# A change to a kernel

A Trainium2 kernel in raw Bass. Each change is traced through the code before it is run; then its result is given, and at the end why.

## The inputs

From the reference program:

~~~python
kernel_name = 'mk_flamingo_gated_d2_seqx_r8_b286d2'
~~~

The reference program's inputs, by name, type and shape:

~~~text
x: float32 [4, 256, 128]
ctx_512: float32 [4, 512, 64]
g_xattn: float32 [2]
g_ffn: float32 [2]
L0_xattn_Wk: float32 [128, 128]
L0_xattn_bk: float32 [128]
L0_xattn_Wq: float32 [128, 128]
L0_xattn_bq: float32 [128]
L0_xattn_Wv: float32 [128, 128]
L0_xattn_bv: float32 [128]
L0_xattn_Wck: float32 [64, 128]
L0_xattn_bck: float32 [128]
L0_xattn_Wcq: float32 [128, 128]
L0_xattn_bcq: float32 [128]
L0_xattn_Wcv: float32 [64, 128]
L0_xattn_bcv: float32 [128]
L0_xattn_Wp: float32 [128, 128]
L0_xattn_bp: float32 [128]
L0_ffn_gate_w: float32 [8, 128]
L0_ffn_wi_gate: float32 [8, 512, 128]
L0_ffn_wi_up: float32 [8, 512, 128]
L0_ffn_wo: float32 [8, 128, 512]
L1_xattn_Wq: float32 [128, 128]
L1_xattn_bq: float32 [128]
L1_xattn_Wk: float32 [64, 128]
L1_xattn_bk: float32 [128]
L1_xattn_Wv: float32 [64, 128]
L1_xattn_bv: float32 [128]
L1_ffn_Wg: float32 [8, 128]
L1_ffn_bg: float32 [8]
L1_ffn_w1: float32 [8, 256, 128]
L1_ffn_w2: float32 [8, 128, 128]
~~~

## The kernel

This version passes the check below. Parts that the changes do not touch are left out, as marked.

~~~python
from contextlib import ExitStack
import concourse.bass as bass
from concourse import mybir
F32 = mybir.dt.float32
BF16 = mybir.dt.bfloat16
U32 = mybir.dt.uint32
ALU = mybir.AluOpType
ACT = mybir.ActivationFunctionType
AX = mybir.AxisListType
P = 128
BANK = 512
EPS = 1e-5
# ... lines 13 to 17 left out
def flamingo_gated_kernel(nc, a, out):
    B, S, D = a["x"].shape
    SC, DC = a["ctx_512"].shape[1:]
    H = 16
    HD = D // H
    SCALE = float(HD) ** -0.5
    NT = B * S // P
    QT = S // P
    NC = B * SC // P
    CT = SC // P
    TOK = B * S
# ... lines 29 to 32 left out
    assert D == P and QT == 2 and CT == 4 and NF1 == 1 and NF0 == 4 and E == 8 and HD == 8
    PAIR, PAR = H // 2, 2
    NPROD = len(Q_PART)
    GROUP = 64 // HD
    M_ROW = NPROD
    QW = 2 * S
    KW = S + SC
    XW = QW + KW
    HA = HD + 1
    QUAD = 4
    ZW = 4 * (D + 1)
    NPT = 2 * 3 * QUAD
    P_BATCHES = 3
    S2_BANK, S2_RING = 4, 3
    ctx = ExitStack()
    with ctx:
        def sb(name, shape, dt=F32):
            return ctx.enter_context(nc.sbuf_tensor(name, shape, dt))
        def sem(name):
            return ctx.enter_context(nc.semaphore(name))
# ... lines 53 to 98 left out
        v_aug = sb("v_aug", [P, NT + NC, H, HA])
        N_P_PARTS = P_BATCHES * 3 * XW // (2 * BANK)
        N_P_MORE = NPT - 2 * (2 * XW // BANK) - N_P_PARTS
        p_more = sb("p_more", [P, N_P_MORE * BANK])
        p_slots = [x.rearrange("p (s n) -> p s n", n=BANK)[:, i, :]
# ... lines 104 to 108 left out
        ot_sb = sb("ot_sb", [P, BANK])
        nmax = sb("nmax", [P, 2, QT, PAR, PAIR // 2, 2])
        nmax_r = sb("nmax_r", [P, QT * PAR, PAIR])
        nmax_p = sb("nmax_p", [P, 2, QT * PAR, 3, PAIR], BF16)
        nmax_t = sb("nmax_t", [2 * PAR * 3 * PAIR // 2, 2, S], BF16)
        o_sb = sb("o_sb", [P, 2, 2 * QT, QUAD, HA])
        o_rec = sb("o_rec", [P, 2, 2 * QT, QUAD])
        o_n = sb("o_n", [P, 2, 2 * QT, QUAD, HD])
        y_sb, y_t = h_sb, h_t
# ... lines 118 to 140 left out
        assert 0 < ST_ROWS[2] <= P and SLOTS % 64 == 0
# ... lines 142 to 171 left out
        psum = ctx.enter_context(nc.psum_tensor("psum", [P, 8 * BANK], F32))
        def bank(i, n=1):
            return psum[:, i * BANK:(i + n) * BANK]
# ... lines 175 to 186 left out
        rstd_in = [sem(f"rstd_in{i}") for i in range(4)]
        h_in = [sem(f"h_in{i}") for i in range(4)]
        job_done = sem("job_done")
        job_act = sem("job_act")
        high_act = sem("high_act")
        rest_in = sem("rest_in")
        mid_in = sem("mid_in")
        parts_in = sem("parts_in")
        early_in = sem("early_in")
        self_in = sem("self_in")
        cat_in = [sem(f"cat_in{n}") for n in range(B)]
        s1_full = sem("s1_full")
        s1_free = sem("s1_free")
        split_in = sem("split_in")
        mrow_in = [sem(f"mrow_in{n}") for n in range(2 * B)]
        s2_full = sem("s2_full")
        p_in = sem("p_in")
        masked = sem("masked")
        pv_done = sem("pv_done")
# ... lines 206 to 211 stand in the diff
        yt_full = sem("yt_full")
        yt_act = sem("yt_act")
        yt_dve = sem("yt_dve")
        gw_full = sem("gw_full")
        gw_in = sem("gw_in")
        proj_full = sem("proj_full")
        x1_in = sem("x1_in")
        x3_in = sem("x3_in")
        x4_in = sem("x4_in")
        ht_full = [sem(f"ht_full{i}") for i in range(4)]
        ht_act = [sem(f"ht_act{i}") for i in range(4)]
        ht_dve = [sem(f"ht_dve{i}") for i in range(4)]
        lg_full = [sem(f"lg_full{i}") for i in range(2)]
        gap_in = [sem(f"gap_in{i}") for i in range(2)]
        e_gap_in = [sem(f"e_gap_in{i}") for i in range(2)]
        pick_in = sem("pick_in")
        zeroed = sem("zeroed")
        put_in = sem("put_in")
        back_in = sem("back_in")
# ... lines 231 to 262 left out
            def link(ins):
                count[0] += 1
                ins.then_inc(s, 1)
                eng.wait_ge(s, count[0])
            return link
        assert NC // 4 == B
# ... lines 269 to 285 left out
        def units_of(part):
            first = PP * (part % 2)
            u = [("cross", part, t, pair) for t in range(QT) for pair in range(first, first + PP)]
            u += [("late", part, 1, g) for g in range(first // 2, (first + PP) // 2)]
            return u + [("early", part, 0, first // 4)]
        TURN_LAG = 2
        N1 = len(units_of(0))
        pass1 = []
        for n in range(NPART):
# ... lines 295 to 297 left out
            pass1 += u
        pass1.append(("turn", NPART - 1))
        turn_at = {u[1]: i for i, u in enumerate(pass1) if u[0] == "turn"}
        split_after = {b: max(i for i, u in enumerate(pass1) if u[0] != "turn" and u[1] == b)
                       for b in range(NPART)}
        LEAD = N1 + 7
        def pass1_before(step):
            return min(len(pass1), LEAD + -(-step * (N1 + 1) // (3 * PP)))
        NHEAD = B * H
        def q_cols(kind):
            return kind * S
        def k_cols(kind):
            return kind * S
        NHT = TOK // BANK
        TPH = BANK // P
# ... lines 313 to 319 left out
        O_BANK = 7
        TAKE_AT = 0
# ... lines 322 to 330 left out
        HALF_AFTER = 1
        DN_BANK = [6, 7, 1, 0]
        def taken_after(i):
            return 0 if i < WEIGH_AFTER else min(i, 2 * (i - WEIGH_AFTER) + 1)
        LG_BANK = [6, 0]
        def every(cat, b, r):
            return cat[r:P:GROUP, b]
        def lay_out_q(b):
            for r in range(NPROD):
                yield every(qcat, b, r), parts[:, b, Q_PART[r], 0:QW]
        def lay_out_k(b, first, end):
            for r in range(NPROD):
                yield every(kcat, b, r)[:, :, first:end], parts[:, b, K_PART[r], QW + first:QW + end]
        SPLIT_DVE = 2
        def wait_laid(eng, b):
            eng.wait_ge(cat_in[b], 16 * 2 * NPROD)
            if b == 0:
                eng.wait_ge(self_in, 16 * NPROD)
        NG = NHEAD // QUAD
# ... lines 350 to 363 stand in the diff
            return 6 * (head // 2) + 2 * part + head % 2
        @block.sync
        def _(sp):
            x_in, c_in = a["x"].rearrange("b (t p) d -> p (b t) d", p=P), a["ctx_512"].rearrange("b (t p) d -> p (b t) d", p=P)
            sp.dma_start(x_sb[:, 0:QT, :], x_in[:, 0:QT, :]).then_inc(in_x[0], 16)
            sp.dma_start(c_sb[:, 0:CT, :], c_in[:, 0:CT, :]).then_inc(in_ctx[0], 16)
            for w, name in ((w_q, "Wq"), (w_cq, "Wcq"), (w_k, "Wk")):
                sp.dma_start(w[:, :], a["L0_xattn_" + name]).then_inc(in_wq, 16)
            sp.dma_start(x_sb[:, QT:NT, :], x_in[:, QT:NT, :]).then_inc(in_x[1], 16)
            sp.dma_start(c_sb[:, CT:NC, :], c_in[:, CT:NC, :]).then_inc(in_ctx[1], 16)
            def pad(b):
                for r in (M_ROW, M_ROW + 1):
                    sp.dma_start(every(kcat, b, r), ones_b[:, :]).then_inc(pad_in[b], 16)
                    sp.dma_start(every(qcat, b, r), zeros[:, 0:QW // 2].bitcast(BF16)).then_inc(pad_in[b], 16)
            def lay_out_batch(b):
                sp.wait_ge(parts_in, b + 1)
                for q, k in zip(lay_out_q(b), lay_out_k(b, 0, KW)):
                    for dst, src in (q, k):
                        sp.dma_start(dst, src).then_inc(cat_in[b], 16)
# ... lines 383 to 385 left out
            for dst, src in lay_out_k(0, S, KW):
# ... lines 387 to 391 left out
            for dst, src in lay_out_k(0, 0, S):
# ... lines 393 to 397 left out
            def load_late():
# ... lines 399 to 404 left out
                load(b1_row[:, :], a["L1_xattn_bq"].unsqueeze(0))
                for w, n in ((w1_k, "k"), (w1_v, "v")):
                    load(w[0:DC, :], a["L1_xattn_W" + n])
                    load(w[DC:DC + 1, :], a["L1_xattn_b" + n].unsqueeze(0))
                assert count[0] == N_IN_LATE, count[0]
# ... lines 410 to 415 left out
            for n in range(NPART):
                sp.wait_ge(s1_free, turn_at[n] + 1)
# ... lines 418 to 429 left out
                if n in (2, 3):
                    for rows, w in zero_rows[n - 2:n - 1]:
                        n_each = rows.shape[0] * rows.shape[1] // P // w
                        sp.dma_start(rows.rearrange("r d -> (r d)").rearrange("(p m w) -> p m w", p=P, w=w),
                                     zeros[:, 0:w].unsqueeze(1).to_broadcast([P, n_each, w])).then_inc(zeroed, 16)
                if n == 4:
                    sp.wait_ge(s2_full, 3 * H * 2)
# ... lines 437 to 447 left out
            for e in range(E):
# ... lines 449 to 454 left out
                if e == E - 1:
# ... lines 456 to 458 left out
                    for s in range(NHT):
                        half = slice(s * TPH, (s + 1) * TPH)
# ... lines 461 to 463 left out
            for s in range(NHT):
                sp.wait_ge(x4_in, s + 1)
                sp.dma_start(out_v[:, s * TPH:(s + 1) * TPH, :], x_sb[:, s * TPH:(s + 1) * TPH, :]).then_inc(stored, 16)
            sp.wait_ge(stored, 16 * NHT)
        @block.gpsimd
        def _(pool):
# ... lines 470 to 481 left out
            def rstd_group(i, first, end):
                tiles = slice(first, end)
                pool.wait_ge(stats_in[i], end)
                link(pool.tensor_scalar(ln_rstd[:, tiles], ln_mv[:, tiles, 1], EPS, None, ALU.add))
# ... lines 486 to 510 left out
            link(pool.tensor_scalar(rank_off[:, :], rank_off[:, :], CAPACITY - 0.5, float(TOK), ALU.is_ge, ALU.mult))
            const(pool.tensor_scalar(rank_off[:, :], rank_off[:, :], -1.0, None, ALU.add))
            for k in range(2):
                const(pool.memset(slot_base[:, k, :], float(k * CAPACITY - 1)))
            const(pool.memset(v_aug[:, :, :, HD:HA], 1.0))
# ... lines 516 to 524 left out
            def normalise(n):
                pool.wait_ge(rec_in, n + 1)
                link(pool.tensor_tensor(o_n[:, n % 2].rearrange("p k h d -> p (k h) d"),
                                        o_sb[:, n % 2].rearrange("p k h d -> p (k h) d")[:, :, 0:HD],
                                        o_rec[:, n % 2].rearrange("p k h -> p (k h)").unsqueeze(2)
                                        .to_broadcast([P, 2 * QT * QUAD, HD]), ALU.mult))
                b, at = n // (H // QUAD), n % (H // QUAD) * QUAD * HD
                pool.tensor_tensor(y_sb[:, QT * b:QT * (b + 1), at:at + QUAD * HD],
                                   o_n[:, n % 2, 0:QT].rearrange("p t h d -> p t (h d)"),
                                   o_n[:, n % 2, QT:2 * QT].rearrange("p t h d -> p t (h d)"),
                                   ALU.add).then_inc(y_in, 1)
            def add_bias():
                pool.wait_ge(in_late, 16 * N_IN_LATE)
                pool.wait_ge(tanh_in, 1)
                link(pool.tensor_scalar(bp_g[:, :], b_p[:, :], tanh_g[:, 0:1], None, ALU.mult))
                pool.tensor_tensor(x1_sb[:, :, :], x_sb[:, :, :], bp_g[:, :].unsqueeze(1).to_broadcast([P, NT, D]),
                                   ALU.add).then_inc(xb_in, 1)
            for head in range(NHEAD):
                if head == 5 * QUAD:
                    add_bias()
                pool.wait_ge(p_in, s2_place[unit_of(head, 0)] + 1)
# ... lines 546 to 556 stand in the diff
            for t in range(NT):
                for k in range(2):
                    pool.indirect_dma_start(out=rows_in[0:E * SLOTS, :],
                                            out_offset=bass.IndirectOffsetOnAxis(ap=put_at[:, k, t:t + 1], axis=0),
                                            in_=h_rows[:, t, :], in_offset=None, bounds_check=E * SLOTS - 1,
                                            oob_is_err=False).then_inc(put_out, 16)
            pool.wait_ge(back_in, 2)
            for e in range(E):
                pool.wait_ge(dn_taken[0], e + 1)
                for t in range(NST):
                    m = ST_ROWS[t]
                    pool.indirect_dma_start(out=rows_back[:, :],
                                            out_offset=bass.IndirectOffsetOnAxis(ap=back_at[0:m, e, t:t + 1], axis=0),
                                            in_=eo[0:m, e % 2, t, :], in_offset=None, bounds_check=2 * TOK - 1,
                                            oob_is_err=False).then_inc(eo_out[e % 2], 16)
            rstd(2)
            rstd(3)
        @block.scalar
        def _(act):
            link = linker(act, act_step)
# ... lines 577 to 581 left out
            act.dma_start(w_ck[DC:DC + 1, :], a["L0_xattn_bck"].unsqueeze(0)).then_inc(in_wck, 16)
            for c, name in ((B_Q, "bq"), (B_CQ, "bcq"), (B_K, "bk")):
                act.dma_start(b_rows[c:c + 1, :], a["L0_xattn_" + name].unsqueeze(0)).then_inc(in_wq, 16)
# ... lines 585 to 589 left out
            for j, (kind, i) in enumerate(jobs):
                if j == job_at("k", 0) + 1:
                    load(w_v[:, :], a["L0_xattn_Wv"])
                    load(b_v[DC:DC + 1, :], a["L0_xattn_bv"].unsqueeze(0))
                    load(w_cv[0:DC, :], a["L0_xattn_Wcv"])
                    load(w_cv[DC:DC + 1, :], a["L0_xattn_bcv"].unsqueeze(0))
                    load(gates[:, 0:2], a["g_xattn"].partition_broadcast(P))
                    load(gates[:, 2:4], a["g_ffn"].partition_broadcast(P))
                    assert count[0] == N_IN_W, count[0]
# ... lines 599 to 608 left out
                elif kind == "xt":
                    act.activation(h_t[:, i * S:(i + 1) * S], src[:, 0:S], ACT.Copy).then_inc(job_act, 1)
                elif kind == "bias":
                    act.activation(b_col[:, :], src[:, 0:3], ACT.Copy).then_inc(job_act, 1)
                elif kind == "q":
                    act.wait_ge(job_act, taken_count(job_at("bias", 0)))
                    act.activation(dst[:, 0:S], src[:, 0:S], ACT.Identity, bias=b_col[:, B_Q:B_Q + 1])
                    act.activation(dst[:, S:QW], src[:, S:QW], ACT.Identity,
                                   bias=b_col[:, B_CQ:B_CQ + 1]).then_inc(job_act, 1)
                elif kind == "k":
                    act.activation(dst[:, QW:QW + S], src[:, 0:S], ACT.Identity,
                                   bias=b_col[:, B_K:B_K + 1]).then_inc(job_act, 1)
                elif kind == "v":
                    act.activation(v_aug[:, QT * i:QT * (i + 1), :, 0:HD],
                                   src[:, 0:QT * D].rearrange("p (t h d) -> p t h d", t=QT, h=H),
                                   ACT.Copy).then_inc(job_act, 1)
                elif kind == "cv":
                    act.activation(v_aug[:, NT + CT * i:NT + CT * (i + 1), :, 0:HD],
                                   src.rearrange("p (t h d) -> p t h d", t=CT, h=H), ACT.Copy).then_inc(job_act, 1)
                else:
                    act.activation(dst[:, QW + S:XW], src[:, :], ACT.Copy).then_inc(job_act, 1)
# ... lines 630 to 634 left out
            def take_values(n):
                act.wait_ge(pv_done, n + 1)
                if n >= 1:
                    act.wait_ge(o_full, n)
                act.activation(ot_sb[:, :], bank(O_BANK), ACT.Copy).then_inc(ot_in, 1)
            act.wait_ge(parts_in, B)
            parts_under = {}
            for i in range(N_P_PARTS):
                for n in range(i * 2 * BANK // (3 * XW), ((i + 1) * 2 * BANK - 1) // (3 * XW) + 1):
                    if n not in parts_under.values():
                        parts_under[NPT - N_P_PARTS + i] = n
            def take_sums(n):
                act.wait_ge(o_full, n + 1)
                if n >= 2:
                    act.wait_ge(y_in, n - 1)
                act.activation(o_sb[:, n % 2], s2_bank(ot_place[n]).rearrange("p (k h c) -> p k h c", k=2 * QT, h=QUAD)
                               [:, :, :, 0:HA], ACT.Copy).then_inc(p_in, 1)
            for u in range(3 * NHEAD):
                head, w = 2 * (u // 6) + u % 2, (S + P if u % 6 < 2 else BANK)
                if u in parts_under:
                    wait_laid(act, parts_under[u])
                act.wait_ge(s2_full, u + 1)
                if u >= NPT and u % (3 * QUAD) == 0:
                    act.wait_ge(pv_done, u // (3 * QUAD) - 1)
# ... lines 659 to 672 stand in the diff
                act.wait_ge(ht_full[i], 1)
                act.activation(h_t[:, 0:BANK], bank(0), ACT.Copy).then_inc(ht_act[i], 1)
            def weigh(layer):
                act.wait_ge(gap_in[layer], 1)
                act.activation(e_gap[:, :], gap[:, :], ACT.Exp).then_inc(e_gap_in[layer], 1)
            def take_weights(e, j):
                k = 3 * e + j
                act.wait_ge(tr_full[0], k + 1)
                if e >= 2:
                    act.wait_ge(dn_full[0], e - 1)
                act.activation(w_t[:, e % 2, j, :], bank(k % 2), ACT.Copy).then_inc(wt_in[0], 1)
            def routed_experts():
                def take_down(e):
                    act.wait_ge(dn_full[0], e + 1)
                    if e >= 2:
                        act.wait_ge(eo_out[e % 2], 48 * (e // 2))
                    act.activation(eo[:, e % 2, 0:2], bank(6)[:, 0:2 * D].rearrange("p (t d) -> p t d", t=2), ACT.Copy)
                    act.activation(eo[0:ST_ROWS[2], e % 2, 2], bank(6)[0:ST_ROWS[2], 2 * D:3 * D],
                                   ACT.Copy).then_inc(dn_taken[0], 1)
                for e in range(E):
# ... lines 693 to 745 left out
        def _(dve):
# ... lines 747 to 751 left out
            def halves(s):
                return range(s * TPH, (s + 1) * TPH)
# ... lines 754 to 760 left out
            def normalise(i, s, x):
                dve.wait_ge(rstd_in[i], s + 1)
                for t in range(*groups_of(i)[s]):
                    dve.tensor_scalar(h_sb[:, t, :], x[:, t, :], ln_mv[:, t, 0:1], ln_rstd[:, t:t + 1],
                                      ALU.subtract, ALU.mult).then_inc(h_in[i], 1)
# ... lines 766 to 770 left out
            normalise(0, 0, x_sb)
# ... lines 772 to 776 left out
            def split(b, first, end, last):
                cols = slice(first, end)
                link(dve.tensor_copy(parts[:, b, 0, cols], qk[:, b, cols]))
                ins = dve.tensor_tensor(qk_r[:, b, cols], qk[:, b, cols], parts[:, b, 0, cols], ALU.subtract)
# ... lines 781 to 785 left out
                link(dve.tensor_copy(parts[:, b, 1, cols], qk_r[:, b, cols]))
                ins = dve.tensor_tensor(parts[:, b, 2, cols], qk_r[:, b, cols], parts[:, b, 1, cols], ALU.subtract)
                ins.then_inc(parts_in if last else early_in, 1)
            dve.wait_ge(job_act, taken_count(job_at("ck", 0)))
            split(0, QW + S, XW, False)
            statistics(0, 2, x_sb)
            normalise(0, 1, x_sb)
            dve.wait_ge(job_act, taken_count(job_at("q", 0)))
            split(0, 0, QW, False)
            normalise(0, 2, x_sb)
            dve.wait_ge(job_act, taken_count(job_at("k", 0)))
            split(0, QW, QW + S, True)
            for b in range(1, SPLIT_DVE):
                dve.wait_ge(job_act, taken_count(job_at("ck", b)))
                split(b, 0, XW, True)
            def split_max(n):
                dve.wait_ge(s1_free, split_after[n] + 1)
                whole = nmax[:, n % 2].rearrange("p t r q k -> p (t r) (q k)")
                part = [nmax_p[:, n % 2, :, i, :] for i in range(3)]
                link(dve.tensor_copy(part[0], whole))
                link(dve.tensor_tensor(nmax_r[:, :, :], whole, part[0], ALU.subtract))
                link(dve.tensor_copy(part[1], nmax_r[:, :, :]))
                dve.tensor_tensor(part[2], nmax_r[:, :, :], part[1], ALU.subtract).then_inc(split_in, 1)
            def divide(n):
                dve.wait_ge(p_in, ot_place[n] + 1)
# ... lines 811 to 818 stand in the diff
                src = bank(2 * (i % 2), 2)
                if u[0] == "turn":
                    if u[1] >= 2:
                        dve.wait_ge(mrow_in[u[1] - 2], 16 * PAR)
                    dve.tensor_copy(nmax_t[:, u[1] % 2, :],
                                    src[0:2 * PAR * 3 * PP, 0:S // 2].bitcast(BF16)).then_inc(s1_free, 1)
                else:
                    kind, b, t, g = u
                    n = {"cross": 1, "late": 2, "early": 4}[kind]
                    g %= PP // n
                    dst = nmax[:, b % 2, t, :, :, int(kind == "cross")]
                    dve.tensor_reduce(dst[:, :, n * g:n * (g + 1)],
                                      src.rearrange("p (r q k) -> p r q k", r=PAR, q=n),
                                      AX.X, ALU.max, negate=True).then_inc(s1_free, 1)
                    if i == split_after[b]:
                        split_max(b)
                if i == 1:
                    wait_taken(dve, max(j for j in range(len(jobs)) if job_bank[j] == O_BANK))
# ... lines 837 to 842 stand in the diff
            dve.tensor_copy(gw_t[:, :, :], bank(4)[:, 0:2 * E].rearrange("p (l e) -> p l e", l=2))
            dve.tensor_copy(b1_col[:, :], bank(4)[:, 2 * E:2 * E + 1]).then_inc(gw_in, 1)
            dve.wait_ge(xb_in, 1)
            for s in range(NHT):
                half = x1_sb[:, s * TPH:(s + 1) * TPH, :].rearrange("p t d -> p (t d)")
                dve.wait_ge(proj_full, s + 1)
                dve.scalar_tensor_tensor(out=half, in0=bank(2 + s), scalar=tanh_g[:, 0:1], in1=half,
                                         op0=ALU.mult, op1=ALU.add).then_inc(x1_in, 1)
            def take_ht(i):
                dve.wait_ge(ht_full[i], 2)
                dve.tensor_copy(h_t[:, BANK:TOK], bank(1)).then_inc(ht_dve[i], 1)
            def choose(layer):
                dve.wait_ge(lg_full[layer], 1)
                src = bank(LG_BANK[layer])[:, 0:NT * E].rearrange("p (t e) -> p t e", t=NT)
                if layer == 0:
                    link(dve.tensor_copy(lg[:, :, :], src))
                else:
                    link(dve.tensor_tensor(lg[:, :, :], src, b_g[:, :].unsqueeze(1).to_broadcast([P, NT, E]), ALU.add))
                for t in range(NT):
# ... lines 862 to 868 left out
                link(dve.tensor_tensor(pick[:, :, :, :].rearrange("p k t e -> p (k t) e"),
                                       iota_e[:, :].unsqueeze(1).to_broadcast([P, 2 * NT, E]),
                                       top_f[:, :, :].rearrange("p k t -> p (k t)").unsqueeze(2)
                                       .to_broadcast([P, 2 * NT, E]), ALU.is_equal))
                if layer == 0:
                    dve.tensor_copy(pick_b[:, :, :, :], pick[:, :, :, :]).then_inc(pick_in, 1)
            def weigh(layer):
                dve.wait_ge(e_gap_in[layer], 1)
                link(dve.tensor_scalar(w_top[:, 1, :], e_gap[:, :], 1.0, None, ALU.add))
                link(dve.reciprocal(w_top[:, 0, :], w_top[:, 1, :]))
                link(dve.tensor_tensor(w_top[:, 1, :], w_top[:, 0, :], e_gap[:, :], ALU.mult))
            def combine():
                link(dve.tensor_tensor(pick[:, :, :, :].rearrange("p k t e -> p (k t) e"),
                                       pick[:, :, :, :].rearrange("p k t e -> p (k t) e"),
                                       w_top[:, :, :].rearrange("p k t -> p (k t)").unsqueeze(2)
                                       .to_broadcast([P, 2 * NT, E]), ALU.mult))
                link(dve.tensor_tensor(comb[:, :, :], pick[:, 0, :, :], pick[:, 1, :, :], ALU.add))
            def flat(x):
                return x[:, :, :].rearrange("p k t -> p (k t)")
            def route():
                link(dve.scalar_tensor_tensor(out=flat(slot_base), in0=flat(top_f), scalar=float(SLOTS),
                                              in1=flat(slot_base), op0=ALU.mult, op1=ALU.add))
                dve.wait_ge(count_full, 1)
                link(dve.tensor_tensor(chosen[:, :, :, :].rearrange("p k t e -> p (k t e)"),
                                       bank(7)[:, 0:2 * NT * E],
                                       pick[:, :, :, :].rearrange("p k t e -> p (k t e)"), ALU.mult))
                link(dve.tensor_reduce(flat(cnt), chosen[:, :, :, :].rearrange("p k t e -> p (k t) e"),
                                       AX.X, ALU.add))
                dve.tensor_scalar(flat(valid), flat(cnt), float(CAPACITY) + 0.5, None, ALU.is_le)
                link(dve.tensor_tensor(flat(slot), flat(slot_base), flat(cnt), ALU.add))
                link(dve.scalar_tensor_tensor(out=flat(put_f), in0=flat(valid), scalar=-FAR, in1=flat(slot),
                                              op0=ALU.mult, op1=ALU.add))
                link(dve.tensor_scalar(flat(put_f), flat(put_f), FAR, None, ALU.add))
                dve.tensor_copy(flat(put_at), flat(put_f)).then_inc(put_in, 1)
                weigh(0)
                link(dve.tensor_tensor(flat(w_top), flat(w_top), flat(valid), ALU.mult))
                link(dve.tensor_scalar(flat(w_top), flat(w_top), tanh_g[:, 2:3], None, ALU.mult))
            def ways_back():
                for e in range(E):
                    dve.wait_ge(xs_in[e], 16 * 2)
                for rows, tiles in ((slice(0, P), slice(0, 2)), (slice(0, ST_ROWS[2]), slice(2, NST))):
                    number = xs[rows, :, tiles, D]
                    f, n = back_f[rows, :, tiles], tiles.stop - tiles.start
                    link(dve.tensor_scalar(f, number, 0.0, FAR, ALU.is_equal, ALU.mult))
                    link(dve.tensor_tensor(f, f, number, ALU.add))
                    link(dve.tensor_tensor(f, f, rank_off[rows, tiles].unsqueeze(1)
                                           .to_broadcast([rows.stop, E, n]), ALU.add))
                    dve.tensor_copy(back_at[rows, :, tiles], f).then_inc(back_in, 1)
            def routed_experts():
# ... lines 918 to 921 left out
                for e in range(E):
                    for f in range(NF0):
# ... lines 924 to 927 left out
                        dve.tensor_tensor(hh[:, e % 2, f, 0:SLOTS], bank(3 + 2 * (i % 2))[:, 0:SLOTS],
                                          sg[:, i % 2, 0:SLOTS], ALU.mult).then_inc(hh_in[0], 1)
# ... lines 930 to 933 left out
                for s in range(NHT):
                    dve.wait_ge(got_in[s], 16 * 2)
                    for t in halves(s):
                        ins = dve.scalar_tensor_tensor(out=x_sb[:, t, :], in0=got[:, 0, t, :],
                                                       scalar=w_top[:, 0, t:t + 1], in1=x1_sb[:, t, :],
                                                       op0=ALU.mult, op1=ALU.add)
                    link(ins)
                    for t in halves(s):
                        ins = dve.scalar_tensor_tensor(out=x_sb[:, t, :], in0=got[:, 1, t, :],
                                                       scalar=w_top[:, 1, t:t + 1], in1=x_sb[:, t, :],
                                                       op0=ALU.mult, op1=ALU.add)
                    link(ins)
                    statistics(2, s, x_sb)
            def dense_experts():
                def take_down(n):
# ... lines 949 to 952 left out
                    for t in range(TPH):
                        src, dst = bank(DN_BANK[n % 4])[:, t * P:(t + 1) * P], acc[:, s * TPH + t, :]
                        weight = comb[:, s * TPH + t, e:e + 1]
                        if e == 0:
                            ins = dve.tensor_scalar(dst, src, weight, None, ALU.mult)
                        else:
                            ins = dve.scalar_tensor_tensor(out=dst, in0=src, scalar=weight, in1=dst,
                                                           op0=ALU.mult, op1=ALU.add)
                    ins.then_inc(dn_taken[1], 1)
                    if e == E - 1:
                        dve.wait_ge(dn_taken[1], n + 1)
                        half = slice(s * TPH, (s + 1) * TPH)
                        whole = "p t d -> p (t d)"
                        dve.scalar_tensor_tensor(out=x_sb[:, half, :].rearrange(whole),
                                                 in0=acc[:, half, :].rearrange(whole), scalar=tanh_g[:, 3:4],
                                                 in1=x1_sb[:, half, :].rearrange(whole),
                                                 op0=ALU.mult, op1=ALU.add).then_inc(x4_in, 1)
                for i in range(len(UNITS1)):
# ... lines 971 to 973 left out
                    dve.tensor_tensor(hh[:, i % 2, 0, :], bank(3 + 2 * (i % 2)), sg[:, i % 2, :],
                                      ALU.mult).then_inc(hh_in[1], 1)
                    if i == HALF_AFTER - 1:
                        normalise(3, 1, x1_sb)
# ... lines 978 to 990 left out
            for s in range(NHT):
                normalise(1, s, x1_sb)
# ... lines 993 to 996 left out
            for s in range(NHT):
                normalise(2, s, x_sb)
# ... lines 999 to 1002 left out
            def add_values(t):
                dve.wait_ge(o1_full, t + 1)
                dve.scalar_tensor_tensor(out=x1_sb[:, t, :], in0=bank(4 + t % 2)[:, 0:D], scalar=s1_rec[:, t:t + 1],
                                         in1=x_sb[:, t, :], op0=ALU.mult, op1=ALU.add).then_inc(x3_in, 1)
                if t % TPH == TPH - 1:
                    dve.wait_ge(x3_in, t + 1)
                    statistics(3, t // TPH, x1_sb)
            max1(0)
            for t in range(NT):
# ... lines 1012 to 1017 left out
                link(dve.reciprocal(s1_rec[:, t:t + 1], s1_sum[:, t:t + 1]))
                link(dve.tensor_tensor(s1_rec[:, t:t + 1], s1_rec[:, t:t + 1], tanh_g[:, 1:2], ALU.mult))
                if t >= 1:
                    add_values(t - 1)
                if t == NT - 2:
                    normalise(3, 0, x1_sb)
# ... lines 1024 to 1026 left out
        def _(pe):
            pe.wait_ge(consts, 1)
            def project(j):
# ... lines 1030 to 1034 left out
                if kind == "xt":
                    for t in range(QT * i, QT * i + QT):
                        pe.wait_ge(h_in[0], t + 1)
                        ins = pe.transpose(dst[:, (t % QT) * P:(t % QT + 1) * P], h_sb[:, t, :], ident[:, :])
                elif kind == "ct":
# ... lines 1040 to 1042 left out
                elif kind == "bias":
                    pe.wait_ge(perm_in, 5)
                    ins = pe.transpose(dst[:, 0:3], b_perm[:, :], ident[0:3, 0:3])
                elif kind == "q":
                    wait_taken(pe, job_at("xt", i))
                    for c in range(2):
                        ins = pe.matmul(dst[:, c * S:(c + 1) * S], w_perm[:, c, :],
                                        h_t[:, i * S:(i + 1) * S], start=True, stop=True)
                elif kind == "k":
                    ins = pe.matmul(dst[:, 0:S], w_perm[:, 2, :],
                                    h_t[:, i * S:(i + 1) * S], start=True, stop=True)
                elif kind == "ck":
# ... lines 1055 to 1060 left out
                elif kind == "v":
                    if i == 0:
                        pe.wait_ge(in_w, 16 * N_IN_W)
                    for t in range(QT):
                        tok = (QT * i + t) * P
# ... lines 1066 to 1077 left out
            def pass1_unit(i):
                u = pass1[i]
                if i >= 2:
                    pe.wait_ge(s1_free, i - 1)
                first = 2 * (i % 2)
                if u[0] == "turn":
                    pe.wait_ge(split_in, u[1] + 1)
                    for t in range(QT):
# ... lines 1086 to 1090 left out
                kind, part, t, g = u
                b = part // 2
# ... lines 1093 to 1095 left out
                if kind == "late" and part == 0:
                    pe.wait_ge(self_in, 16 * NPROD)
                heads = {"cross": 1, "late": 2, "early": 4}[kind]
                if kind != "cross":
                    for par in range(PAR):
                        dst, w = bank(first + par), BANK // heads
                        for n in range(heads):
                            pe.matmul(dst[:, (n + 1) * w - P:(n + 1) * w], ident_b[:, :], mask_b[:, :],
                                      start=(n == 0), stop=False, skip_group_check=True)
                for n in range(heads):
                    for par in range(PAR):
                        half = slice(64 * par, 64 * par + 64)
                        q, k = qcat[half, b, heads * g + n], kcat[half, b, heads * g + n]
                        dst = bank(first + par)
                        if kind == "cross":
                            ins = pe.matmul(dst, q[:, S + t * P:S + (t + 1) * P], k[:, S:KW], start=True, stop=True)
                        elif kind == "late":
                            ins = pe.matmul(dst[:, n * S:(n + 1) * S], q[:, P:S], k[:, 0:S], start=False, stop=True,
# ... lines 1114 to 1117 left out
                ins.then_inc(s1_full, 1)
            def scores2(step):
                pair, part = step // 3, step % 3
                b, g = pair // PAIR, pair % PAIR
                place = s2_place[2 * step + 1]
                if place >= S2_RING:
                    pe.wait_ge(p_in, place - S2_RING + 1)
                if g % PP == 0 and part == 0:
                    pe.wait_ge(mrow_in[pair // PP], 16 * PAR)
                for c in range(2):
                    for par in range(PAR):
                        half = slice(64 * par, 64 * par + 64)
                        dst, q, k = s2_bank(s2_place[2 * step + par]), qcat[half, b, g], kcat[half, b, g]
                        if part > 0:
                            key = S + (2 * (part - 1) + c) * P
                            ins = pe.matmul(dst[:, c * S:(c + 1) * S], k[:, key:key + P], q[:, S:QW],
                                            start=True, stop=True)
                        elif c == 0:
                            ins = pe.matmul(dst[:, 0:S], k[:, 0:P], q[:, 0:S], start=True, stop=True)
                        else:
# ... lines 1138 to 1171 stand in the diff
            ROUNDS = 2 + CT
            wait_taken(pe, max(j for j in range(N_FIRST) if job_bank[j] < 4))
            done = 0
            while done < pass1_before(0):
                if done == 2:
                    pe.wait_ge(consts, N_CONSTS)
                pass1_unit(done)
                if done < N_TO_MIX:
                    project(N_FIRST + done)
                done += 1
# ... lines 1182 to 1209 stand in the diff
                pe.wait_ge([yt_act, yt_dve][s], 1)
                for t in range(TPH):
                    tok = (s * TPH + t) * P
                    ins = pe.matmul(bank(2 + s)[:, t * P:(t + 1) * P], y_t[:, tok:tok + P], w_p[:, :],
                                    start=True, stop=True)
                ins.then_inc(proj_full, 1)
            def transpose_half(i, s):
                for t in range(TPH):
                    pe.wait_ge(h_in[i], s * TPH + t + 1)
                    ins = pe.transpose(bank(s)[:, t * P:(t + 1) * P], h_sb[:, s * TPH + t, :], ident[:, :])
                ins.then_inc(ht_full[i], 1)
            def transpose_h(i):
                for s in range(NHT):
                    transpose_half(i, s)
            def router(layer):
                pe.wait_ge(gw_in, 1)
                for t in range(NT):
                    pe.wait_ge((ht_act if t < TPH else ht_dve)[1 + 2 * layer], 1)
                    ins = pe.matmul(bank(LG_BANK[layer])[:, t * E:(t + 1) * E], h_t[:, t * P:(t + 1) * P], gw_t[:, layer, :],
# ... lines 1229 to 1279 left out
            def dense_experts():
                transpose_half(3, 0)
                def go_down(n):
# ... lines 1283 to 1286 left out
                    for t in range(TPH):
# ... lines 1288 to 1290 left out
                for i, (s, e) in enumerate(UNITS1):
# ... lines 1292 to 1304 left out
                    elif i == HALF_AFTER + 1:
                        for n in range(i):
                            go_down(n)
                    elif i > HALF_AFTER + 1:
# ... lines 1309 to 1351 left out
            def scores1(t):
                pe.wait_ge(q1_act, t // TPH + 1)
                if t >= 2:
                    pe.wait_ge(p1_in, t - 1)
                b = t // QT
                pe.matmul(bank(t % 2), q1_t[:, t // TPH, t % TPH * P:(t % TPH + 1) * P], k1_t[:, b * SC:(b + 1) * SC],
                          start=True, stop=True).then_inc(sc1_full, 1)
            def values1(t):
# ... lines 1360 to 1364 left out
                for c in range(CT):
                    ins = pe.matmul(bank(4 + t % 2)[:, 0:D], p1_t[:, t % 2, c * P:(c + 1) * P], v1[:, CT * (t // QT) + c, :],
# ... lines 1367 to 1403 left out
~~~

## The check

Each version is built for the chip and then run in the instruction-level simulator with its race detector on. The run must end, and the outputs must be finite and agree with the reference within bounds. A version can fail by a data race, a semaphore race, a deadlock, NaN or inf, wrong values, a read of memory that it has not written, or a refusal by the build. The simulator fills memory that was never written with NaN and refuses most reads of bytes that still belong to an earlier tile.

## Change 1, to the kernel above

~~~diff
--- before.py
+++ after.py
@@ -206,6 +206,7 @@
         ot_in = sem("ot_in")
         o_full = sem("o_full")
         o_clear = sem("o_clear")
+        y_tail = sem("y_tail")
         rec_in = sem("rec_in")
         y_in = sem("y_in")
         xb_in = sem("xb_in")
@@ -350,14 +351,19 @@
         STEPS = 3 * QUAD // 2
         TURN_AT = 1
         ROUNDS_AT = ((), (0, 1), (2,), (3,), (4,), (5,))
+        TAIL = NG - 5
+        assert pass1_before(STEPS * (TAIL + 2)) == len(pass1)
+        TURN_BANK = 3
+        O_BANKS = (O_BANK, 2)
+        def o_bank(n):
+            return O_BANKS[max(n - TAIL, 0) % 2]
         s2_place, ot_place = {}, {}
         for step in range(STEPS * (NG + 1)):
             if step < STEPS * NG:
                 for par in range(PAR):
                     s2_place[2 * step + par] = len(s2_place) + len(ot_place)
-            if step % STEPS == TURN_AT and step >= 2 * STEPS:
+            if step % STEPS == TURN_AT and 2 * STEPS <= step < (TAIL + 2) * STEPS:
                 ot_place[step // STEPS - 2] = len(s2_place) + len(ot_place)
-        ot_place[NG - 1] = len(s2_place) + len(ot_place)
         def s2_bank(place):
             return bank(S2_BANK + place % S2_RING)
         def unit_of(head, part):
@@ -546,11 +552,8 @@
                 diag = p_slots[unit_of(head, 0) % NPT].rearrange("p (c q) -> p c q", q=P)[:, 0:3:2, :]
                 pool.affine_select(out=diag, in_=diag, pattern=[[0, 2], [1, P]], compare_op=ALU.is_ge, fill=0.0,
                                    base=0, channel_multiplier=-1).then_inc(masked, 1)
-                if head % QUAD == QUAD - 1 and head >= 3 * QUAD:
+                if head % QUAD == QUAD - 1 and 3 * QUAD <= head < (TAIL + 3) * QUAD:
                     normalise(head // QUAD - 3)
-            normalise(NHEAD // QUAD - 3)
-            normalise(NHEAD // QUAD - 2)
-            normalise(NHEAD // QUAD - 1)
             rstd(1)
             pool.wait_ge(zeroed, 16 * N_ZERO)
             pool.wait_ge(put_in, 1)
@@ -659,14 +662,10 @@
                 act.activation(p_slots[u % NPT][:, 0:w], s2_bank(s2_place[u])[:, 0:w], ACT.Exp,
                                scale=SCALE).then_inc(p_in, 1)
                 n, k = u // (3 * QUAD), u % (3 * QUAD)
-                if k == TAKE_AT and n >= 2:
+                if k == TAKE_AT and 2 <= n < TAIL + 2:
                     take_values(n - 2)
-                if k == 2 * TURN_AT + 1 and n >= 2:
+                if k == 2 * TURN_AT + 1 and 2 <= n < TAIL + 2:
                     take_sums(n - 2)
-            take_values(NG - 2)
-            take_sums(NG - 2)
-            take_values(NG - 1)
-            take_sums(NG - 1)
             act.wait_ge(yt_full, 1)
             act.activation(y_t[:, 0:BANK], bank(0), ACT.Copy).then_inc(yt_act, 1)
             def take_ht(i):
@@ -811,8 +810,9 @@
                 dve.reciprocal(o_rec[:, n % 2].rearrange("p k h -> p (k h)"),
                                o_sb[:, n % 2].rearrange("p k h d -> p (k h) d")[:, :, HD]).then_inc(rec_in, 1)
             sums_after = {}
-            for n in range(NHEAD // QUAD):
-                at = min(pass1_before(STEPS * (n + 2) + TURN_AT) + 1, len(pass1) - 1)
+            for n in range(TAIL):
+                at = pass1_before(STEPS * (n + 2) + TURN_AT) + 1
+                assert at < len(pass1)
                 sums_after.setdefault(at, []).append(n)
             for i, u in enumerate(pass1):
                 dve.wait_ge(s1_full, i + 1)
@@ -837,6 +837,27 @@
                     dve.memset(bank(O_BANK), 0.0).then_inc(o_clear, 1)
                 for n in sums_after.get(i, ()):
                     divide(n)
+            def take_values(n):
+                dve.wait_ge(pv_done, n + 1)
+                dve.wait_ge(o_full, n)
+                dve.tensor_copy(ot_sb[:, :], bank(o_bank(n))).then_inc(ot_in, 1)
+            def divide_last(n):
+                dve.wait_ge(o_full, n + 1)
+                dve.wait_ge(y_in, min(n - 1, TAIL))
+                turned = bank(TURN_BANK).rearrange("p (k h c) -> p k h c", k=2 * QT, h=QUAD)
+                link(dve.reciprocal(o_rec[:, n % 2], turned[:, :, :, HD]))
+                link(dve.tensor_tensor(o_n[:, n % 2], turned[:, :, :, 0:HD],
+                                       o_rec[:, n % 2].unsqueeze(3).to_broadcast([P, 2 * QT, QUAD, HD]), ALU.mult))
+                b, at = n // (H // QUAD), n % (H // QUAD) * QUAD * HD
+                dve.tensor_tensor(y_sb[:, QT * b:QT * (b + 1), at:at + QUAD * HD],
+                                  o_n[:, n % 2, 0:QT].rearrange("p t h d -> p t (h d)"),
+                                  o_n[:, n % 2, QT:2 * QT].rearrange("p t h d -> p t (h d)"),
+                                  ALU.add).then_inc(y_tail, 1)
+            dve.wait_ge(s1_free, len(pass1))
+            dve.memset(bank(O_BANKS[1]), 0.0).then_inc(o_clear, 1)
+            for n in range(TAIL, NG):
+                take_values(n)
+                divide_last(n)
             dve.wait_ge(yt_full, 2)
             dve.tensor_copy(y_t[:, BANK:TOK], bank(1)).then_inc(yt_dve, 1)
             dve.wait_ge(gw_full, 1)
@@ -1138,34 +1159,45 @@
                             ins = pe.matmul(dst[:, S:S + P], k[:, P:S], q[:, P:S], start=True, stop=True)
                         if c == 1:
                             ins.then_inc(s2_full, 1)
-            def values(n, r):
+            def values(n, r, heads=range(QUAD)):
+                part = 0 if r < 2 else 1 + (r - 2) // 2
                 if r == 0:
-                    if n >= 1:
+                    if n <= TAIL:
                         pe.wait_ge(ot_in, n)
                     else:
-                        pe.wait_ge(o_clear, 1)
-                    pe.wait_ge(masked, QUAD * (n + 1))
-                if r == 2:
+                        pe.wait_ge(ot_in, n - 1)
+                    pe.wait_ge(o_clear, 1 + int(n > TAIL))
+                    pe.wait_ge(masked, QUAD * n + heads[-1] + 1)
+                if n == NG - 1:
+                    pe.wait_ge(p_in, s2_place[unit_of(QUAD * n + heads[-1], part)] + 1)
+                elif r == 2:
                     pe.wait_ge(p_in, s2_place[3 * QUAD * (n + 1) - 1] + 1)
-                for j in range(QUAD):
+                for j in heads:
                     head = QUAD * n + j
                     b, h = head // H, head % H
+                    p = p_slots[unit_of(head, part) % NPT]
                     if r < 2:
-                        p = p_slots[unit_of(head, 0) % NPT][:, (0 if r == 0 else S):(S if r == 0 else S + P)]
+                        p = p[:, (0 if r == 0 else S):(S if r == 0 else S + P)]
                         cols, v = slice(r * P, S), QT * b + r
                     else:
                         c = r - 2
-                        p = p_slots[unit_of(head, 1 + c // 2) % NPT][:, (c % 2) * S:(c % 2 + 1) * S]
+                        p = p[:, (c % 2) * S:(c % 2 + 1) * S]
                         cols, v = slice(S, 2 * S), NT + CT * b + c
-                    ins = pe.matmul(bank(O_BANK)[32 * j:32 * j + HA, cols], v_aug[:, v, h, :], p,
+                    ins = pe.matmul(bank(o_bank(n))[32 * j:32 * j + HA, cols], v_aug[:, v, h, :], p,
                                     start=r in (0, 2), stop=r in (1, ROUNDS - 1), skip_group_check=True)
-                if r == ROUNDS - 1:
+                if r == ROUNDS - 1 and heads[-1] == QUAD - 1:
                     ins.then_inc(pv_done, 1)
             def turn_values(n):
                 pe.wait_ge(ot_in, n + 1)
-                if ot_place[n] >= S2_RING:
-                    pe.wait_ge(p_in, ot_place[n] - S2_RING + 1)
-                dst = s2_bank(ot_place[n])
+                if n < TAIL:
+                    if ot_place[n] >= S2_RING:
+                        pe.wait_ge(p_in, ot_place[n] - S2_RING + 1)
+                    dst = s2_bank(ot_place[n])
+                else:
+                    pe.wait_ge(s1_free, len(pass1))
+                    if n > TAIL:
+                        pe.wait_ge(y_tail, n - TAIL)
+                    dst = bank(TURN_BANK)
                 for k in range(2 * QT):
                     ins = pe.transpose(dst[:, k * P:(k + 1) * P], ot_sb[:, k * P:(k + 1) * P], ident[:, :])
                 ins.then_inc(o_full, 1)
@@ -1182,28 +1214,35 @@
             for j in range(N_FIRST + done, len(jobs)):
                 project(j)
             wait_taken(pe, len(jobs) - 1)
-            for step in range(STEPS * (NG + 1)):
+            for step in range(STEPS * NG):
                 n, k = step // STEPS, step % STEPS
                 while done < pass1_before(step):
                     pass1_unit(done)
                     done += 1
-                if n < NG:
-                    scores2(step)
+                scores2(step)
                 if n >= 2 and k == TURN_AT:
                     turn_values(n - 2)
                 if n >= 1:
                     for r in ROUNDS_AT[k]:
                         values(n - 1, r)
+            for r in range(ROUNDS):
+                values(NG - 1, r, range(0, 2))
+            turn_values(NG - 2)
+            for r in range(ROUNDS):
+                values(NG - 1, r, range(2, QUAD))
             turn_values(NG - 1)
             pe.wait_ge(in_late, 16 * N_IN_LATE)
-            pe.wait_ge(p_in, ot_place[NG - 1] + 1)
+            pe.wait_ge(p_in, len(s2_place) + len(ot_place))
             for layer in range(2):
                 pe.transpose(bank(4)[:, layer * E:(layer + 1) * E], gw_rows[:, layer, :], ident[0:E, 0:E])
             pe.transpose(bank(4)[:, 2 * E:2 * E + 1], b1_row[:, :], ident[0:1, 0:1]).then_inc(gw_full, 1)
             pe.wait_ge(s1_free, len(pass1))
             for s in range(NHT):
                 for t in range(TPH):
-                    pe.wait_ge(y_in, H // QUAD * ((s * TPH + t) // QT + 1))
+                    ready = H // QUAD * ((s * TPH + t) // QT + 1)
+                    pe.wait_ge(y_in, min(ready, TAIL))
+                    if ready > TAIL:
+                        pe.wait_ge(y_tail, ready - TAIL)
                     ins = pe.transpose(bank(s)[:, t * P:(t + 1) * P], y_sb[:, s * TPH + t, :], ident[:, :])
                 ins.then_inc(yt_full, 1)
             for s in range(NHT):
~~~

### Trace

1. The hunks in order.
 - New semaphore `y_tail`.
 - New `TAIL`, `TURN_BANK = 3`, `O_BANKS = (7, 2)`, `o_bank`. `ot_place` is limited to steps below `(TAIL + 2) * STEPS`, and the final place is removed.
 - Pool: `normalise` stops at head `(TAIL + 3) * QUAD`; the three trailing calls go.
 - ScalarE: `take_values`/`take_sums` stop at group `TAIL + 2`; four trailing calls go.
 - VectorE: `sums_after` covers `TAIL` groups. New code: memset of bank 2, `take_values`, `divide_last` (ot_sb, o_rec, o_n, y_sb, bank 3).
 - TensorE: `values` takes a head range, new waits and bank `o_bank(n)`; `turn_values` gets a second branch onto bank 3.
 - TensorE tail: loop shortened to `STEPS * NG`, last group split, new waits on `p_in`, `y_in`, `y_tail`.

2. Constants. `QT == 2` gives S=256, and CT=4 gives SC=512. `bank(1)` copied into `y_t[:, BANK:TOK]` gives TOK=1024, so B=4, NT=8, NHEAD=64, NG=16, TAIL=11, STEPS=6. `b = part // 2` and `first = PP * (part % 2)` over 8 pairs give NPART=8, PP=4. N1 = 8+2+1 = 11, and with 8 turns len(pass1)=96. LEAD=18, so `pass1_before(step)` = min(96, 18+step). The new assert: step 78 gives 96. It holds. `at` = 18+6(n+2)+1+1; for n=10 that is 92 < 96. Both asserts hold. Lines 295 to 297 are left out, but the arithmetic lands exactly on the asserted value.

3. Does the ring count still agree between TensorE and ScalarE? `ot_place` is set at steps 13, 19, ..., 73 for n=0..10, after both scores of that step. ScalarE issues `take_sums(n-2)` after u with `k == 3`, so u=12n+3, the second unit of step 6n+1, for n=2..12. The order is identical. Total `p_in` = 192+11 = 203, which is `len(s2_place) + len(ot_place)`, the new wait before the bank 4 transposes. Every ring bank has been read by then. TensorE's new loop of 96 steps reaches all scores, and turns 0..13 are issued in it (m=2..15); 14 and 15 follow by hand. Closed.

4. `ot_in` now has two incrementing engines. Can a wait be met by the wrong one? ScalarE supplies 1..11. VectorE's first, for n=11, comes after `dve.wait_ge(o_full, n)` = 11. The eleventh `o_full` comes from `turn_values(10)`, which waited `ot_in` 11. The increments are therefore ordered. `y_in` stays with Pool, `y_tail` and `o_clear` with VectorE only. For n=0 the wait is `ot_in` 0, which is trivially true, and `o_clear` 1 still follows. No semaphore race.

5. Output banks. `o_bank`: 0..11 use bank 7, then 12→2, 13→7, 14→2, 15→7. n=11 waits `ot_in` 11 (group 10 copied). n=12 waits `ot_in` 11 and `o_clear` 2. n=13 waits `ot_in` 12 (group 11 left bank 7). n=14 waits 13, n=15 waits 14. Each is the previous user of the same bank.
 Bank 2 belongs to pass 1 until its end; `dve.wait_ge(s1_free, len(pass1))` precedes the memset, and unit 95, on banks 2 and 3, is the last. TensorE touches bank 2 only after `o_clear` 2. No collision.

6. Does the whole-bank copy of bank 2 read stale or NaN rows? The matmuls fill 9 rows of each 32. The rest is the memset's zero, and the Trainium skill's PSUM page says `first_mm` clears bits, not data, so the zeros stay. The second `start` at r=2 clears bits only after r=1 has accumulated into the first half. In group 15 heads 0,1 and heads 2,3 lie in separate quadrants, so their groups do not disturb each other.

7. Bank 3 and `turn_values`. n=11 waits `s1_free` 96; n=12..15 wait `y_tail` 1..4, so group n-1 has been read out of bank 3 completely (both readers are linked before the add). Four transposes cover all 512 columns. VectorE reads after `o_full` n+1. Closed.

8. Do o_n, o_rec and ot_sb hazards survive? n=11 needs `y_in` 10, so `normalise(9)` has left slot 1. n=12 needs `y_in` 11, so `normalise(10)` has left slot 0. For n=13, slot 1 was read by VectorE's unlinked add of n=11. VectorE does not wait on `y_tail`; is the write ordered? It waits `o_full` 14, whose transpose waited `y_tail` 2. Adds 11 and 12 are complete. n=14 and 15 repeat this. ot_sb: VectorE's copy n waits `o_full` n, so the transposes of n-1 have finished reading it.

9. Deadlock. TensorE reaches step 78 with pass 1 fully issued. VectorE at unit 92 runs `divide(10)`, waiting on `take_sums(10)`, which needs `turn_values(10)` of step 73 and `y_in` 9. Unit 92 is issued at step 75, later than step 73. `normalise(10)` runs at head 55 (16th-group limit 56), after u=163, step 81. It does not wait on anything later.
 `turn_values(11)` at step 79 needs `ot_in` 12: pass 1 done, `pv_done` 12 from step 77. `turn_values(12)` at 85 needs `y_tail` 1, which needs `o_full` 12 from step 79 and `y_in` 10, from head 51, u=151, step 75. `turn_values(13)` at 91 needs `y_tail` 2, thus `y_in` 11 from step 81. No cycle.
 ScalarE at u=180 waits `pv_done` 14, from step 89. Step 90's scores do not precede that. Closed.
 Tail: `turn_values(14)` needs `ot_in` 15 (`pv_done` 15 at step 95, `o_full` 14) and `y_tail` 3. `turn_values(15)` needs `ot_in` 16 (`pv_done` 16 from heads 2,3, `o_full` 15) and `y_tail` 4. Both are available.

10. Inputs of the split group 15. For heads 0,1, `unit_of(61, part)` = 181+2·part covers units 180+2·part and 181+2·part; masked 62 covers the diagonals. For heads 2,3, `unit_of(63, part)` and masked 64. For n<15, `masked` equals 4(n+1) and r=2 waits for the group's last unit. `pv_done` rises only with heads ending at 3; the Trainium skill's TensorE page says matmuls complete in program order, so it covers all four. Closed.

11. Legality on VectorE. `reciprocal` reads bank 3 as [P,4,4] with strides 128 and 32. The multiply has one PSUM input (`turned`) and one SBUF input (o_rec), within the one-PSUM-input rule. Its free dims are 4×4×8; the Trainium skill describes tensor_tensor as three 3-D patterns and takes partitions separately, so three free dims fit. o_rec broadcasts with step 0 at the end. The add has 2×32 shapes like Pool's. Memset and copies are fp32. `link` is VectorE's own.

12. Downstream of the tail. yt waits: `ready` is 4, 8, 12, 16; for 12, `y_in` 11 and `y_tail` 1; for 16, `y_tail` 5. Those give exactly batches 2 and 3 complete. The projection writes banks 2 and 3 after TensorE itself has passed `y_tail` 5, by which time VectorE's reads of both banks have ended. Pool's `rstd(1)` keeps its own statistics wait. The removed ScalarE block took its o_full and y_in waits with it, and no printed reader depended on them.

13. Weighing: no fault is found. The riskiest access is the reuse of o_n and bank 3 by VectorE without a wait of its own on `y_tail`; it is closed by `pe.wait_ge(y_tail, n - TAIL)` ahead of `o_full`. The residual risk is in the builder's handling of the three-free-dim multiply and in left-out lines. The forecast is a pass.

Verdict before the run: it passes the check (chance of passing: 87 in 100).

### Result

The version passed the check. It also gave the right result on a Trainium2 chip.

## Why change 1 passed

A near version failed with a data race:

~~~text
RaceCondition: Single-core race (core 0)
WRITE(psum) without proper synchronization with prior op READ(psum) which is DVE instruction #186, but this WRITE is only synchronized with DVE instructions through #185.
Prior Instruction I-1870 : DVE TensorCopy wait:S[mrow_in5]>=32 out=[dt.bfloat16@nmax_t_set+256:[[512, 48], [1, 256]]] in=[dt.bfloat16@psum_set+2048:[[8192, 48], [1, 256]]]  update:S[s1_free]++1
Current Instruction I-1871 : DVE Memset out=[dt.float32@psum_set+1024:[[4096, 128], [1, 512]]] mode=Const constant=0  update:S[o_clear]++1
~~~

From that version to this one:

~~~diff
--- before.py
+++ after.py
@@ -207,5 +207,4 @@
         o_full = sem("o_full")
         o_clear = sem("o_clear")
-        o_taken = sem("o_taken")
         y_tail = sem("y_tail")
         rec_in = sem("rec_in")
@@ -855,4 +854,5 @@
                                   o_n[:, n % 2, QT:2 * QT].rearrange("p t h d -> p t (h d)"),
                                   ALU.add).then_inc(y_tail, 1)
+            dve.wait_ge(s1_free, len(pass1))
             dve.memset(bank(O_BANKS[1]), 0.0).then_inc(o_clear, 1)
             for n in range(TAIL, NG):
~~~

The easiest place to break is VectorE's reuse of bank 2. The last pass 1 unit is index 95; `src = bank(2 * (i % 2), 2)` puts it on banks 2 and 3, and its `dve.tensor_copy(nmax_t[:, u[1] % 2, :], ...)` reads bank 2. The next VectorE work printed after the loop is `dve.memset(bank(O_BANKS[1]), 0.0)` on that same bank. `dve.wait_ge(s1_free, len(pass1))` between them, on 96, waits for the copy's own increment.

The near version lacks that line, and its message names exactly this pair. The read starts at bf16 element 2048, which is fp32 element 1024, where the memset writes. The copy's wait on `mrow_in5` marks turn 7, the last. The memset was synchronised with VectorE only through #185, while the read is #186.

The deciding rule comes from the message: VectorE's queue order alone does not satisfy the race detector for a write after a read. The skill's Vector page measures a stale read-after-write on one engine without a semaphore; it gives no measurement for this write-after-read.

The other reuses hold too: `pe.wait_ge(y_tail, n - TAIL)` protects bank 3 from n=12 on and, through `o_full`, the `o_n` slots from n=13 on; before that the waits on `s1_free` and `y_in` do. The `o_taken` line is only a declaration.

The trace in hindsight. The forecast was right. Step 5 decided it: it quoted `dve.wait_ge(s1_free, len(pass1))` ahead of the memset and placed unit 95 on banks 2 and 3. One detail is false: step 9 calls 56 the 16th-group limit, but `(TAIL + 3) * QUAD` is 14 groups of four heads, so head 55 ends the 14th group; the step's conclusion does not rest on it. Step 13 ranked the `o_n` and bank 3 reuse as riskiest; the near run shows the bank 2 memset failing once its wait is absent. Step 2 inferred 8 parts and PP=4 around left-out lines; `mrow_in5` and the 48 partitions in the message agree. Step 13's doubt over the three free dims, which step 11 had argued fit from the skill's 3-D pattern remark, is settled: the build took it, and the chip gave the right result.

To carry over. To carry over, when VectorE is given a write to PSUM bytes that its own preceding instruction reads, check for a wait that covers that read's completion, or an explicit drain, between the two, since queue order did not satisfy the race detector here.
